# First full version of a two-layer cross-attention and mixture-of-experts kernel in raw Bass with hand-placed semaphores

A Trainium2 kernel in raw Bass, reviewed for correctness before it was run.

## The reference

~~~python
import numpy as np
import jax
import jax.numpy as jnp
def _softmax(x, axis=-1):
    return jax.nn.softmax(x, axis=axis)
def _gelu(x):
    return jax.nn.gelu(x, approximate=True)
def _silu(x):
    return jax.nn.silu(x)
def _sigmoid(x):
    return jax.nn.sigmoid(x)
def _layernorm(x, axis=-1, eps=1e-05):
    m = jnp.mean(x, axis=axis, keepdims=True)
    v = jnp.var(x, axis=axis, keepdims=True)
    return (x - m) / jnp.sqrt(v + eps)
def _scatter_add(tgt, idx, src, axis=0):
    return tgt.at[idx].add(src)
def _segment_sum(src, seg, n):
    return jax.ops.segment_sum(src, seg, n)
kernel_name = 'mk_xattn_ffn_d2_seqx_r4_332004'
def setup_inputs(seed: int=0):
    np.random.seed(seed)
    _w = jnp.asarray
    def _rec_inputs():
        import jax
        import jax.numpy as jnp
        _rk = jax.random.key(seed)
        x = -0.0002928 + 1 * jax.random.normal(jax.random.fold_in(_rk, 1), (2, 512, 256), jnp.float32)
        _lenS = 512 - jax.random.randint(jax.random.fold_in(_rk, 7), (2,), 0, max(1, 512 // 4) + 1, jnp.int32)
        _lenS2 = 1024 - jax.random.randint(jax.random.fold_in(_rk, 8), (2,), 0, max(1, 1024 // 4) + 1, jnp.int32)
        _ctx_1024P = jax.random.normal(jax.random.fold_in(_rk, 11), (2, 16, 256), jnp.float32)
        _ctx_1024c = jax.random.dirichlet(jax.random.fold_in(_rk, 511), 0.3 * jnp.ones((16,), jnp.float32), (2, 1024))
        _ctx_1024t = jnp.einsum('bsk,bkd->bsd', _ctx_1024c, _ctx_1024P)
        _ctx_1024t = _ctx_1024t * jax.lax.rsqrt(jnp.mean(jnp.square(_ctx_1024t)) + 1e-12) * 0.953939
        ctx_1024 = -1.39393e-06 + 0.999914 * (_ctx_1024t + 0.3 * jax.random.normal(jax.random.fold_in(_rk, 611), (2, 1024, 256), jnp.float32))
        _validS = jnp.arange(512)[None, :] < _lenS[:, None]
        _validS2 = jnp.arange(1024)[None, :] < _lenS2[:, None]
        _causal = jnp.tril(jnp.ones((512, 512), dtype=bool))
        mask_1x1xSxS2_ik0 = jnp.where(jnp.broadcast_to(_validS2[0:1, None, None, :], (1, 1, 512, 1024)), 0, 1).astype(jnp.int32)
        mask_BxSxS2_bk0 = jnp.logical_not(jnp.broadcast_to(_validS2[:, None, :], (2, 512, 1024)))
        return (x, ctx_1024, mask_1x1xSxS2_ik0, mask_BxSxS2_bk0)
    x, ctx_1024, mask_1x1xSxS2_ik0, mask_BxSxS2_bk0 = _rec_inputs()
    def _L0_xattn_setup():
        import jax, jax.numpy as jnp
        import numpy as np
        D_MODEL = 256
        NUM_HEADS = 16
        HEAD_DIM = D_MODEL // NUM_HEADS
        B, S = (2, 512)
        key = jax.random.key(seed)
        ks = jax.random.split(key, 12)
        s = 0.02
        inp = {'Q': jax.random.normal(ks[0], (B, S, D_MODEL), jnp.float32), 'K': jax.random.normal(ks[1], (B, S, D_MODEL), jnp.float32), 'V': jax.random.normal(ks[2], (B, S, D_MODEL), jnp.float32), 'mask': jnp.tril(jnp.ones((S, S), jnp.int32))[None, None, :, :], 'Wq': jax.random.normal(ks[3], (D_MODEL, D_MODEL), jnp.float32) * s, 'bq': jnp.zeros((D_MODEL,), jnp.float32), 'Wk': jax.random.normal(ks[4], (D_MODEL, D_MODEL), jnp.float32) * s, 'bk': jnp.zeros((D_MODEL,), jnp.float32), 'Wv': jax.random.normal(ks[5], (D_MODEL, D_MODEL), jnp.float32) * s, 'bv': jnp.zeros((D_MODEL,), jnp.float32), 'Wo': jax.random.normal(ks[6], (D_MODEL, D_MODEL), jnp.float32) * s, 'bo': jnp.zeros((D_MODEL,), jnp.float32)}
        return inp
    _L0_xattn_all = _L0_xattn_setup()
    _L0_xattn_in = {k: v for k, v in _L0_xattn_all.items() if k in ('Wq', 'bq', 'Wk', 'bk', 'Wv', 'bv', 'Wo', 'bo')}
    del _L0_xattn_all
    def _L0_ffn_setup():
        import jax, jax.numpy as jnp
        import numpy as np
        B, T, E, C, H, G = (2, 512, 8, 256, 512, 16)
        key = jax.random.key(seed)
        ks = jax.random.split(key, 7)
        return {'hidden_states': jax.random.normal(ks[0], (B, T, C), jnp.float32), 'w_red': jax.random.normal(ks[1], (C, G), jnp.float32) * 0.02, 'wg': jax.random.normal(ks[2], (E, G), jnp.float32), 'W1': jax.random.normal(ks[3], (E, C, H), jnp.float32) * 0.02, 'b1': jax.random.normal(ks[4], (E, H), jnp.float32) * 0.02, 'W2': jax.random.normal(ks[5], (E, H, C), jnp.float32) * 0.02, 'b2': jax.random.normal(ks[6], (E, C), jnp.float32) * 0.02}
    _L0_ffn_all = _L0_ffn_setup()
    _L0_ffn_in = {k: v for k, v in _L0_ffn_all.items() if k in ('w_red', 'wg', 'W1', 'b1', 'W2', 'b2')}
    del _L0_ffn_all
    def _L1_xattn_setup():
        import jax, jax.numpy as jnp
        import numpy as np
        EPS = 1e-05
        NEG_BIAS = -1000000000.0
        N_HEADS = 16
        def layer_norm(x, gamma, beta):
            mu = jnp.mean(x, axis=-1, keepdims=True)
            var = jnp.mean(jnp.square(x - mu), axis=-1, keepdims=True)
            return (x - mu) * jax.lax.rsqrt(var + EPS) * gamma + beta
        def split_heads(x, n_heads):
            b, s, d = x.shape
            return x.reshape(b, s, n_heads, d // n_heads).transpose(0, 2, 1, 3)
        key = jax.random.key(seed)
        ks = jax.random.split(key, 12)
        B, S, D = (2, 512, 256)
        inp = {'query_antecedent': jax.random.normal(ks[0], (B, S, D), jnp.float32), 'key_antecedent': jax.random.normal(ks[1], (B, S, D), jnp.float32), 'value_antecedent': jax.random.normal(ks[2], (B, S, D), jnp.float32), 'mask': jnp.tril(jnp.ones((S, S), jnp.bool_))[None].repeat(B, axis=0), 'Wq': jax.random.normal(ks[3], (D, D), jnp.float32) * (1.0 / np.sqrt(D)), 'Wk': jax.random.normal(ks[4], (D, D), jnp.float32) * (1.0 / np.sqrt(D)), 'Wv': jax.random.normal(ks[5], (D, D), jnp.float32) * (1.0 / np.sqrt(D)), 'gq': jnp.ones((D,), jnp.float32), 'bq': jnp.zeros((D,), jnp.float32), 'gk': jnp.ones((D,), jnp.float32), 'bk': jnp.zeros((D,), jnp.float32), 'gv': jnp.ones((D,), jnp.float32), 'bv': jnp.zeros((D,), jnp.float32)}
        return inp
    _L1_xattn_all = _L1_xattn_setup()
    _L1_xattn_in = {k: v for k, v in _L1_xattn_all.items() if k in ('Wq', 'Wk', 'Wv', 'gq', 'bq', 'gk', 'bk', 'gv', 'bv')}
    del _L1_xattn_all
    def _L1_ffn_setup():
        import jax, jax.numpy as jnp
        import numpy as np
        H, I, E_ROUTED, TOP_K = (256, 704, 7, 2)
        B, S = (4, 512)
        def _expert(h, g, u, d):
            return jnp.einsum('...i,hi->...h', jax.nn.silu(h @ g.T) * (h @ u.T), d)
        key = jax.random.key(seed)
        ks = jax.random.split(key, 10)
        sc = 0.02
        return {'x': jax.random.normal(ks[0], (B, S, H), dtype=jnp.float32), 'sg': jax.random.normal(ks[1], (I, H), dtype=jnp.float32) * sc, 'su': jax.random.normal(ks[2], (I, H), dtype=jnp.float32) * sc, 'sd': jax.random.normal(ks[3], (H, I), dtype=jnp.float32) * sc, 'rg': jax.random.normal(ks[4], (E_ROUTED, I, H), dtype=jnp.float32) * sc, 'ru': jax.random.normal(ks[5], (E_ROUTED, I, H), dtype=jnp.float32) * sc, 'rd': jax.random.normal(ks[6], (E_ROUTED, H, I), dtype=jnp.float32) * sc, 'wr': jax.random.normal(ks[7], (E_ROUTED, H), dtype=jnp.float32) * sc, 'rb': jnp.zeros((E_ROUTED,), dtype=jnp.float32)}
    _L1_ffn_all = _L1_ffn_setup()
    _L1_ffn_in = {k: v for k, v in _L1_ffn_all.items() if k in ('sg', 'su', 'sd', 'rg', 'ru', 'rd', 'wr', 'rb')}
    del _L1_ffn_all
    return {'x': x, 'ctx_1024': ctx_1024, 'mask_1x1xSxS2_ik0': mask_1x1xSxS2_ik0, 'mask_BxSxS2_bk0': mask_BxSxS2_bk0, 'L0_xattn_Wq': _L0_xattn_in['Wq'], 'L0_xattn_bq': _L0_xattn_in['bq'], 'L0_xattn_Wk': _L0_xattn_in['Wk'], 'L0_xattn_bk': _L0_xattn_in['bk'], 'L0_xattn_Wv': _L0_xattn_in['Wv'], 'L0_xattn_bv': _L0_xattn_in['bv'], 'L0_xattn_Wo': _L0_xattn_in['Wo'], 'L0_xattn_bo': _L0_xattn_in['bo'], 'L0_ffn_w_red': _L0_ffn_in['w_red'], 'L0_ffn_wg': _L0_ffn_in['wg'], 'L0_ffn_W1': _L0_ffn_in['W1'], 'L0_ffn_b1': _L0_ffn_in['b1'], 'L0_ffn_W2': _L0_ffn_in['W2'], 'L0_ffn_b2': _L0_ffn_in['b2'], 'L1_xattn_Wq': _L1_xattn_in['Wq'], 'L1_xattn_Wk': _L1_xattn_in['Wk'], 'L1_xattn_Wv': _L1_xattn_in['Wv'], 'L1_xattn_gq': _L1_xattn_in['gq'], 'L1_xattn_bq': _L1_xattn_in['bq'], 'L1_xattn_gk': _L1_xattn_in['gk'], 'L1_xattn_bk': _L1_xattn_in['bk'], 'L1_xattn_gv': _L1_xattn_in['gv'], 'L1_xattn_bv': _L1_xattn_in['bv'], 'L1_ffn_sg': _L1_ffn_in['sg'], 'L1_ffn_su': _L1_ffn_in['su'], 'L1_ffn_sd': _L1_ffn_in['sd'], 'L1_ffn_rg': _L1_ffn_in['rg'], 'L1_ffn_ru': _L1_ffn_in['ru'], 'L1_ffn_rd': _L1_ffn_in['rd'], 'L1_ffn_wr': _L1_ffn_in['wr'], 'L1_ffn_rb': _L1_ffn_in['rb']}
def reference(x, ctx_1024, mask_1x1xSxS2_ik0, mask_BxSxS2_bk0, L0_xattn_Wq, L0_xattn_bq, L0_xattn_Wk, L0_xattn_bk, L0_xattn_Wv, L0_xattn_bv, L0_xattn_Wo, L0_xattn_bo, L0_ffn_w_red, L0_ffn_wg, L0_ffn_W1, L0_ffn_b1, L0_ffn_W2, L0_ffn_b2, L1_xattn_Wq, L1_xattn_Wk, L1_xattn_Wv, L1_xattn_gq, L1_xattn_bq, L1_xattn_gk, L1_xattn_bk, L1_xattn_gv, L1_xattn_bv, L1_ffn_sg, L1_ffn_su, L1_ffn_sd, L1_ffn_rg, L1_ffn_ru, L1_ffn_rd, L1_ffn_wr, L1_ffn_rb):
    import jax
    import jax.numpy as jnp
    def _L0_xattn_ref(Q, K, V, mask, Wq, bq, Wk, bk, Wv, bv, Wo, bo):
        import jax, jax.numpy as jnp
        import numpy as np
        D_MODEL = 256
        NUM_HEADS = 16
        HEAD_DIM = D_MODEL // NUM_HEADS
        B, S = (2, 512)
        b, sq, _ = Q.shape
        sk = K.shape[1]
        q = Q @ Wq.T + bq
        k = K @ Wk.T + bk
        v = V @ Wv.T + bv
        q = q.reshape(b, sq, NUM_HEADS, HEAD_DIM).transpose(0, 2, 1, 3)
        k = k.reshape(b, sk, NUM_HEADS, HEAD_DIM).transpose(0, 2, 1, 3)
        v = v.reshape(b, sk, NUM_HEADS, HEAD_DIM).transpose(0, 2, 1, 3)
        scores = jnp.einsum('bhqd,bhkd->bhqk', q, k) / jnp.sqrt(jnp.asarray(HEAD_DIM, q.dtype))
        scores = jnp.where(mask == 0, jnp.asarray(-jnp.inf, scores.dtype), scores)
        attn = jax.nn.softmax(scores, axis=-1)
        out = jnp.einsum('bhqk,bhkd->bhqd', attn, v)
        out = out.transpose(0, 2, 1, 3).reshape(b, sq, D_MODEL)
        return out @ Wo.T + bo
    def _L0_ffn_ref(hidden_states, w_red, wg, W1, b1, W2, b2):
        import jax, jax.numpy as jnp
        import numpy as np
        B, T, E, C, H, G = (2, 512, 8, 256, 512, 16)
        b, t, c = hidden_states.shape
        x = hidden_states.reshape(-1, c)
        x_red = x @ w_red
        wg_n = wg / jnp.maximum(jnp.linalg.norm(wg, axis=1, keepdims=True), 0.0001)
        logits = x_red @ wg_n.T
        gates = jax.nn.softmax(logits, axis=1)
        scores = jnp.max(gates, axis=1)
        idx = jnp.argmax(gates, axis=1)
        h = jnp.einsum('nc,ech->neh', x, W1) + b1[None]
        h = jnp.take_along_axis(h, idx[:, None, None], axis=1)[:, 0, :]
        h = jax.nn.gelu(h, approximate=False)
        o = jnp.einsum('nh,ehc->nec', h, W2) + b2[None]
        o = jnp.take_along_axis(o, idx[:, None, None], axis=1)[:, 0, :]
        o = o * scores[:, None]
        return o.reshape(b, t, c)
    def _L1_xattn_ref(query_antecedent, key_antecedent, value_antecedent, mask, Wq, Wk, Wv, gq, bq, gk, bk, gv, bv):
        import jax, jax.numpy as jnp
        import numpy as np
        EPS = 1e-05
        NEG_BIAS = -1000000000.0
        N_HEADS = 16
        def layer_norm(x, gamma, beta):
            mu = jnp.mean(x, axis=-1, keepdims=True)
            var = jnp.mean(jnp.square(x - mu), axis=-1, keepdims=True)
            return (x - mu) * jax.lax.rsqrt(var + EPS) * gamma + beta
        def split_heads(x, n_heads):
            b, s, d = x.shape
            return x.reshape(b, s, n_heads, d // n_heads).transpose(0, 2, 1, 3)
        q = layer_norm(query_antecedent @ Wq, gq, bq)
        k = layer_norm(key_antecedent @ Wk, gk, bk)
        v = layer_norm(value_antecedent @ Wv, gv, bv)
        qh, kh, vh = (split_heads(t, N_HEADS) for t in (q, k, v))
        dk = qh.shape[-1]
        sim = jnp.einsum('bhqd,bhkd->bhqk', qh / jnp.sqrt(jnp.float32(dk)), kh)
        bias = NEG_BIAS * (~mask).astype(sim.dtype)[:, None]
        masked = sim + bias
        weights = jax.nn.softmax(masked, axis=-1)
        outh = jnp.einsum('bhqk,bhkd->bhqd', weights, vh)
        B, H, S, dh = outh.shape
        out = outh.transpose(0, 2, 1, 3).reshape(B, S, H * dh)
        return out
    def _L1_ffn_ref(x, sg, su, sd, rg, ru, rd, wr, rb):
        import jax, jax.numpy as jnp
        import numpy as np
        H, I, E_ROUTED, TOP_K = (256, 704, 7, 2)
        B, S = (4, 512)
        def _expert(h, g, u, d):
            return jnp.einsum('...i,hi->...h', jax.nn.silu(h @ g.T) * (h @ u.T), d)
        shared_out = _expert(x, sg, su, sd)
        logits = x @ wr.T + rb
        probs = jax.nn.softmax(logits, axis=-1)
        scores, idx = jax.lax.top_k(probs, TOP_K)
        scores = scores / scores.sum(axis=-1, keepdims=True)
        w = jnp.sum(scores[..., None] * jax.nn.one_hot(idx, E_ROUTED, dtype=x.dtype), axis=-2)
        out = shared_out
        for e in range(E_ROUTED):
            out = out + w[..., e:e + 1] * _expert(x, rg[e], ru[e], rd[e])
        return out
    x = x + _L0_xattn_ref(_layernorm(x, axis=-1), ctx_1024, ctx_1024, mask_1x1xSxS2_ik0, L0_xattn_Wq, L0_xattn_bq, L0_xattn_Wk, L0_xattn_bk, L0_xattn_Wv, L0_xattn_bv, L0_xattn_Wo, L0_xattn_bo)
    x = x + _L0_ffn_ref(_layernorm(x, axis=-1), L0_ffn_w_red, L0_ffn_wg, L0_ffn_W1, L0_ffn_b1, L0_ffn_W2, L0_ffn_b2)
    x = x + _L1_xattn_ref(_layernorm(x, axis=-1), ctx_1024, ctx_1024, mask_BxSxS2_bk0, L1_xattn_Wq, L1_xattn_Wk, L1_xattn_Wv, L1_xattn_gq, L1_xattn_bq, L1_xattn_gk, L1_xattn_bk, L1_xattn_gv, L1_xattn_bv)
    x = x + _L1_ffn_ref(_layernorm(x, axis=-1), L1_ffn_sg, L1_ffn_su, L1_ffn_sd, L1_ffn_rg, L1_ffn_ru, L1_ffn_rd, L1_ffn_wr, L1_ffn_rb)
    return x
_drawn_inputs = setup_inputs
def setup_inputs(seed=0):
    import zlib
    import numpy as np
    out = dict(_drawn_inputs(seed))
    spreads = {'L0_xattn_bq': (0.0, 0.8),
     'L0_xattn_bk': (0.0, 2.0),
     'L0_xattn_bv': (0.0, 0.289),
     'L0_xattn_bo': (0.0, 0.1),
     'L1_xattn_gq': (1.0, 0.2),
     'L1_xattn_bq': (0.0, 0.504),
     'L1_xattn_gk': (1.0, 0.2),
     'L1_xattn_bk': (0.0, 2.0),
     'L1_xattn_gv': (1.0, 0.2),
     'L1_xattn_bv': (0.0, 0.1),
     'L1_ffn_rb': (0.0, 0.8)}
    factors = {'L0_xattn_Wq': 8.0,
     'L0_xattn_Wk': 8.0,
     'L0_ffn_w_red': 4.377,
     'L0_ffn_wg': 4.445,
     'L0_ffn_W1': 4.387,
     'L0_ffn_b1': 8.0,
     'L0_ffn_W2': 4.249,
     'L0_ffn_b2': 8.0,
     'L1_ffn_rg': 3.326,
     'L1_ffn_ru': 3.286,
     'L1_ffn_rd': 3.285,
     'L1_ffn_wr': 4.074,
     'L1_ffn_sg': 3.188,
     'L1_ffn_su': 2.946,
     'L1_ffn_sd': 2.91}
    for name, (base, spread) in spreads.items():
        noise = np.random.default_rng([zlib.crc32(name.encode()), seed]).standard_normal(out[name].shape)
        drawn = base * np.exp(spread * noise) if base else spread * noise
        out[name] = jnp.asarray(drawn.astype(out[name].dtype))
    for name, factor in factors.items():
        out[name] = (out[name] * factor).astype(out[name].dtype)
    return out
~~~

## The kernel

A first version; none has passed the check yet.

The kernel runs both layers (layer norm, 16-head cross-attention over a 1024-row context, then an eight-expert FFN) with the residual `X` kept in SBUF throughout. Attention scores keep near-fp32 accuracy by splitting q and k into three bf16 parts, stacked through DRAM scratch into one 96-row contraction. The FFN computes all experts densely, weights them by a gate, and prefetches the next expert's weights into the other of two slots that alias `QS` and `KS`. Every compute instruction increments its engine's semaphore (on TensorE only the last matmul or transpose of each group), each named DMA stream has its own, and `wait` emits only waits not already covered.

~~~python
from contextlib import ExitStack
import concourse.bass as bass
from concourse import mybir
F32 = mybir.dt.float32
BF16 = mybir.dt.bfloat16
I32 = mybir.dt.int32
U8 = mybir.dt.uint8
ALU = mybir.AluOpType
ACT = mybir.ActivationFunctionType
AX = mybir.AxisListType.X
D = 256
H = 16
HD = 16
NB = 2
S = 512
SK = 1024
NT = NB * S // 128
VW = HD + 1
E0, F0 = 8, 512
E1, F1 = 8, 704
NJ1 = 6
EPS = 1e-5
Q_PART = (0, 0, 0, 1, 1, 2)
K_PART = (0, 1, 2, 0, 1, 0)
NSTACK = 16 * len(Q_PART)
def build(nc, A, out):
    ctx = ExitStack()
    pe, dve, act, pool, sp = nc.tensor, nc.vector, nc.scalar, nc.gpsimd, nc.sync
    def sem(name):
        return ctx.enter_context(nc.semaphore(name))
    own = {id(pe): sem("s_pe"), id(dve): sem("s_dve"), id(act): sem("s_act"), id(pool): sem("s_pool")}
    count = {}
    seen = {}
    def inc(ins, s, n=1):
        ins.then_inc(s, n)
        count[id(s)] = count.get(id(s), 0) + n
        return (s, count[id(s)])
    def wait(eng, *tokens):
        for t in tokens:
            if t is None:
                continue
            if isinstance(t, list):
                wait(eng, *t)
                continue
            s, v = t
            if seen.get((id(eng), id(s)), 0) < v:
                eng.wait_ge(s, v)
                seen[(id(eng), id(s))] = v
    def done(eng, ins):
        return inc(ins, own[id(eng)])
    def V(ins):
        return done(dve, ins)
    def C(ins):
        return done(act, ins)
    def M(ins):
        return done(pe, ins)
    def G(ins):
        return done(pool, ins)
    def sb(name, shape, dt):
        return ctx.enter_context(nc.sbuf_tensor(name, shape, dt))
    dsem = {}
    def dma(eng, name, dst, src, **kw):
        if name not in dsem:
            dsem[name] = sem("d_" + name)
        return inc(eng.dma_start(dst, src, **kw), dsem[name], 16)
    X = sb("X", [128, NT, D], F32)
    XN = sb("XN", [128, NT, D], F32)
    XT = sb("XT", [128, 2, NT * 128], F32)
    CT = sb("CT", [128, 2, NB * SK], F32)
    FE = sb("FE", [128, 2, 1024], F32)
    SP = sb("SP", [128, 3, 2, 1024], BF16)
    QS = sb("QS", [128, H, NB * S], BF16)
    KS = sb("KS", [128, H, SK], BF16)
    VV = sb("VV", [128, 8, H, VW], F32)
    MV = sb("MV", [128, 16, 2], F32)
    ST = sb("ST", [128, 16, 6], F32)
    NW = sb("NW", [128, 5, 16], F32)
    ident = sb("ident", [128, 128], F32)
    WP = sb("WP", [128, 4, 2, D], F32)
    BC = sb("BC", [128, 8, D], F32)
    bcol = sb("bcol", [128, 2, 2], F32)
    SM = sb("SM", [128, 2, SK], F32)
    MB = sb("MB", [128, SK], F32)
    MI = sb("MI", [128, SK], I32)
    MU = MI[:, 0:SK // 4].bitcast(U8)
    mx = sb("mx", [128, 2, H], F32)
    nmx = sb("nmx", [128, H], F32)
    okr = sb("okr", [128, H], F32)
    rl = sb("rl", [128, H], F32)
    ACC = sb("ACC", [128, NT, D], F32)
    HB = sb("HB", [128, 2, F1], F32)
    HT = sb("HT", [128, 2, NJ1, 128], F32)
    WU = QS[:, :, :].rearrange("p h n -> p (h n)").bitcast(F32)[:, 0:8 * F1].rearrange("p (s k n) -> p s k n", s=2, k=2)
    WD = KS[:, :, :].rearrange("p h n -> p (h n)").bitcast(F32)[:, 0:2 * NJ1 * D].rearrange("p (s k n) -> p s k n", s=2, k=NJ1)
    B1 = sb("B1", [128, 2, F0], F32)
    B2 = sb("B2", [128, 2, D], F32)
    iota_e = sb("iota_e", [128, E0], F32)
    LG = sb("LG", [128, NT, E0], F32)
    R1 = sb("R1", [128, NT, E0], F32)
    R2 = sb("R2", [128, NT, E0], F32)
    OH = sb("OH", [128, 2, NT, E0], F32)
    GW = sb("GW", [128, NT, E0], F32)
    rs = sb("rs", [128, 6, NT], F32)
    wred = sb("wred", [128, 2, 16], F32)
    wr = sb("wr", [128, 2, E1 - 1], F32)
    rbb = sb("rbb", [128, E1 - 1], F32)
    xrT = sb("xrT", [16, NB * S], F32)
    wg = sb("wg", [8, 16], F32)
    wgs = sb("wgs", [8, 8], F32)
    wgn = sb("wgn", [8, 16], F32)
    wgT = sb("wgT", [16, 8], F32)
    PS = ctx.enter_context(nc.psum_tensor("PS", [128, 8, 512], F32))
    sd_q = nc.dram_tensor("scratch_q", [3, D, 1024], BF16).ap()
    sd_k = nc.dram_tensor("scratch_k", [3, D, 1024], BF16).ap()
    PT = AT = PV_T = None
    rel = [None] * 8
    def bb(ap, n):
        return ap.unsqueeze(2).to_broadcast([ap.shape[0], ap.shape[1], n])
    t_x = dma(sp, "x", X[:, :, :], A["x"].rearrange("(t p) c -> p t c", p=128))
    t_ct = dma(act, "ct", CT[:, :, :], A["ctxT"].rearrange("(k p) n -> p k n", p=128))
    def row_bc(ap):
        return ap.rearrange("(a n) -> a n", a=1).to_broadcast([128, ap.shape[0]])
    def load_proj(l, after):
        wait(pool, after)
        t = None
        for i, n in enumerate(["WqT", "WkT", "WvT", "WoT"] if l == 0 else ["Wq", "Wk", "Wv"]):
            t = dma(pool, "wp", WP[:, i, :, :], A[f"L{l}_xattn_{n}"].rearrange("(k p) n -> p k n", p=128))
        if l == 0:
            for i, n in enumerate(["bq", "bk"]):
                t = dma(pool, "wp", bcol[:, i, :], A[f"L0_xattn_{n}"].rearrange("(k p) -> p k", p=128), allow_slow_non_contiguous=True)
            for i, n in enumerate(["bv", "bo"]):
                t = dma(pool, "wp", BC[:, i, :], row_bc(A[f"L0_xattn_{n}"]))
        else:
            for i, n in enumerate(["gq", "bq", "gk", "bk", "gv", "bv"]):
                t = dma(pool, "wp", BC[:, i, :], row_bc(A[f"L1_xattn_{n}"]))
        return t
    t_wp = load_proj(0, None)
    t_small = [
        dma(pool, "small", wred[:, :, :], A["L0_ffn_w_red"].rearrange("(k p) g -> p k g", p=128)),
        dma(pool, "small", wg[:, :], A["L0_ffn_wg"]),
        dma(pool, "small", wr[:, :, :], A["L1_ffn_wrT"].rearrange("(k p) g -> p k g", p=128), allow_slow_non_contiguous=True),
        dma(pool, "small", rbb[:, :], row_bc(A["L1_ffn_rb"])),
    ]
    t_id0 = G(pool.memset(ident[:, :], 0.0))
    wait(pool, t_id0)
    t_id = G(pool.affine_select(out=ident[:, :], in_=ident[:, :], compare_op=ALU.not_equal, fill=1.0, base=0,
                                pattern=[[-1, 128]], channel_multiplier=1))
    t_iota = G(pool.iota(iota_e[:, :], pattern=[[1, E0]], base=0, channel_multiplier=0,
                         allow_small_or_imprecise_dtypes=True))
    t_ones = V(dve.memset(VV[:, :, :, HD:VW], 1.0))
    def rsqrt(n, t_var, var, eps):
        a, b, y, t = (NW[:, i, 0:n] for i in range(4))
        wait(dve, t_var)
        V(dve.tensor_scalar(a, var, eps, -0.5, ALU.add, ALU.mult))
        wait(dve, V(dve.tensor_scalar(b, var, eps, None, ALU.add)))
        wait(dve, V(dve.tensor_scalar(y.bitcast(I32), b.bitcast(I32), -0.5, float(0x5F3759DF), ALU.mult, ALU.add)))
        for _ in range(4):
            wait(dve, V(dve.tensor_tensor(t, y, y, ALU.mult)))
            wait(dve, V(dve.tensor_tensor(t, t, a, ALU.mult)))
            last = V(dve.scalar_tensor_tensor(y, t, 1.5, y, ALU.add, ALU.mult))
            wait(dve, last)
        return y, last
    def layernorm(srcs, dsts, t_src):
        n = len(srcs)
        wait(dve, t_src)
        for i, s in enumerate(srcs):
            t = V(dve.bn_stats(ST[:, i, :], s))
        wait(dve, t)
        for i in range(n):
            t = V(dve.bn_aggr(MV[:, i, :], ST[:, i, :]))
        y, _ = rsqrt(n, t, MV[:, 0:n, 1], EPS)
        toks = []
        for i, (s, d) in enumerate(zip(srcs, dsts)):
            toks.append(V(dve.tensor_scalar(d, s, MV[:, i, 0:1], y[:, i:i + 1], ALU.subtract, ALU.mult)))
        return toks
    state = {"alt": 0}
    def evac(dst, src, t):
        state["alt"] ^= 1
        if state["alt"]:
            wait(act, t)
            return C(act.activation(dst, src, ACT.Copy))
        wait(dve, t)
        return V(dve.tensor_copy(dst, src))
    def transpose_blocks(src_of, ntile, dstT, toks, bank0=0):
        outs = []
        for t in range(ntile):
            bk = bank0 + t % 2
            wait(pe, t_id, toks[t], rel[bk])
            for k in range(2):
                m = pe.transpose(PS[:, bk, k * 128:(k + 1) * 128], src_of(t)[:, k * 128:(k + 1) * 128], ident[:, :])
            tk = M(m)
            rel[bk] = evac(dstT[:, :, t * 128:(t + 1) * 128], PS[:, bk, 0:256].rearrange("p (k n) -> p k n", k=2), tk)
            outs.append(rel[bk])
        return outs
    def split_store(n, t_f, sd, dst, parts):
        wait(dve, t_f)
        wait(dve, state.get("sp_free"))
        f = FE[:, :, 0:n]
        t = V(dve.tensor_copy(SP[:, 0, :, 0:n], f))
        wait(dve, t)
        t = V(dve.tensor_tensor(f, f, SP[:, 0, :, 0:n], ALU.subtract))
        wait(dve, t)
        t = V(dve.tensor_copy(SP[:, 1, :, 0:n], f))
        wait(dve, t)
        t = V(dve.tensor_tensor(f, f, SP[:, 1, :, 0:n], ALU.subtract))
        wait(dve, t)
        t = V(dve.tensor_copy(SP[:, 2, :, 0:n], f))
        state["fe_free"] = t
        wait(sp, t)
        for s in range(3):
            tw = dma(sp, "split_out", sd[s].rearrange("(k p) n -> p k n", p=128)[:, :, 0:n], SP[:, s, :, 0:n])
        state["sp_free"] = tw
        wait(sp, tw)
        wait(sp, state.get("stack_free"))
        for i, s in enumerate(parts):
            td = dma(sp, "stack_in", dst[16 * i:16 * i + 16, :, 0:n],
                     sd[s].rearrange("(h d) n -> d h n", d=HD)[:, :, 0:n])
        return td
    def proj_T(i, src, n, bias, scale, t_src):
        toks = []
        for fb in range(2):
            for c in range(0, n, 512):
                bk = 2 + (fb * (n // 512) + c // 512) % 2
                wait(pe, t_wp, t_src, rel[bk])
                for k in range(2):
                    m = pe.matmul(PS[:, bk, :], WP[:, i, k, fb * 128:(fb + 1) * 128], src[:, k, c:c + 512],
                                  start=(k == 0), stop=(k == 1))
                tk = M(m)
                wait(dve, tk, state.get("fe_free"))
                rel[bk] = V(dve.tensor_scalar(FE[:, fb, c:c + 512], PS[:, bk, :], bias[:, fb:fb + 1], scale,
                                              ALU.add, ALU.mult))
                toks.append(rel[bk])
        return toks
    def proj_rows(i, src, cols, bank, t_src):
        wait(pe, t_wp, t_src, rel[bank])
        for j, c in enumerate(cols):
            for k in range(2):
                m = pe.matmul(PS[:, bank, j * 256:(j + 1) * 256], src[:, k, c:c + 128], WP[:, i, k, :],
                              start=(k == 0), stop=(k == 1))
        return M(m)
    def norm_proj(i, g, src, cols, dsts, t_src):
        toks = []
        for c in range(0, len(cols), 4):
            part = cols[c:c + 4]
            tks = [proj_rows(i, src, part[0:2], 4, t_src), proj_rows(i, src, part[2:4], 5, t_src)]
            srcs = [PS[:, 4 + j // 2, (j % 2) * 256:(j % 2 + 1) * 256] for j in range(4)]
            tn = layernorm(srcs, [XN[:, j, :] for j in range(4)], tks)
            rel[4] = rel[5] = tn[-1]
            wait(dve, tn[-1])
            for j in range(4):
                t1 = V(dve.tensor_tensor(XN[:, j, :], XN[:, j, :], BC[:, g, :], ALU.mult))
            wait(dve, t1)
            for j in range(4):
                wait(dve, state.get("nd_free"))
                toks.append(V(dve.tensor_tensor(dsts(c + j), XN[:, j, :] if i != 2 else XN[:, j, :].rearrange("p (h d) -> p h d", d=HD),
                                                BC[:, g + 1, :] if i != 2 else BC[:, g + 1, :].rearrange("p (h d) -> p h d", d=HD), ALU.add)))
        return toks
    def attention(l, t_in):
        nonlocal t_wp
        toks = layernorm([X[:, t, :] for t in range(NT)], [XN[:, t, :] for t in range(NT)], t_in)
        t_xt = transpose_blocks(lambda t: XN[:, t, :], NT, XT, toks)
        if l == 0:
            t_f = proj_T(0, XT, 1024, bcol[:, 0, :], 0.25, t_xt)
        else:
            tq = norm_proj(0, 0, XT, [128 * t for t in range(NT)], lambda j: ACC[:, j, :], t_xt)
            wait(act, state.get("fe_free"))
            wait(dve, state.get("fe_free"))
            t_f = transpose_blocks(lambda t: ACC[:, t, :], NT, FE, tq)
            wait(dve, t_f)
            t_f = V(dve.tensor_scalar(FE[:, :, :], FE[:, :, :], 0.25, None, ALU.mult))
        t_qs = split_store(1024, t_f, sd_q, QS, Q_PART)
        state["stack_free"] = None
        it = 0
        pv_last = None
        for b in range(NB):
            cols = [b * SK + 128 * k for k in range(8)]
            wait(pe, t_ct)
            if l == 0:
                t_f = proj_T(1, CT[:, :, b * SK:(b + 1) * SK], SK, bcol[:, 1, :], 1.0, t_ct)
            else:
                tq = norm_proj(1, 2, CT, cols, lambda j: ACC[:, j, :], t_ct)
                wait(act, state.get("fe_free"))
                wait(dve, state.get("fe_free"))
                t_f = transpose_blocks(lambda t: ACC[:, t, :], NT, FE, tq)
            t_ks = split_store(SK, t_f, sd_k, KS, K_PART)
            if l == 0:
                for c in range(0, 8, 2):
                    tk = proj_rows(2, CT, cols[c:c + 2], 4 + c // 2 % 2, t_ct)
                    wait(dve, tk, t_ones, pv_last)
                    for j in range(2):
                        t_v = V(dve.tensor_tensor(VV[:, c + j, :, 0:HD],
                                                  PS[:, 4 + c // 2 % 2, j * 256:(j + 1) * 256].rearrange("p (h d) -> p h d", d=HD),
                                                  BC[:, 0, :].rearrange("p (h d) -> p h d", d=HD), ALU.add))
                    rel[4 + c // 2 % 2] = t_v
            else:
                state["nd_free"] = pv_last
                t_v = norm_proj(2, 4, CT, cols, lambda j: VV[:, j, :, 0:HD], t_ct)[-1]
                state["nd_free"] = None
            for qb in range(4):
                t = b * 4 + qb
                if l == 0:
                    wait(sp, state.get("mi_free"))
                    t_m = dma(sp, "mask", MI[:, :], A["mask0"][qb * 128:(qb + 1) * 128, :])
                    msrc, mval = MI[:, :], -3.0e38
                else:
                    wait(sp, state.get("mi_free"))
                    t_m = dma(sp, "mask", MU, A["mask1"][b, qb * 128:(qb + 1) * 128, :])
                    msrc, mval = MU, -1.0e9
                wait(dve, t_m, state.get("mb_free"))
                t_mb = V(dve.tensor_scalar(MB[:, :], msrc, 0.0, mval, ALU.is_equal, ALU.mult))
                state["mi_free"] = t_mb
                t_exp = [None, None]
                prev = None
                def finish(h, p, t_e):
                    wait(pe, t_e, t_v)
                    for half in range(2):
                        bk = 4 + half
                        wait(pe, rel[bk])
                        for j in range(4):
                            kb = half * 4 + j
                            m = pe.transpose(PS[:, bk, j * 128:(j + 1) * 128], SM[:, p, kb * 128:(kb + 1) * 128], ident[:, :])
                        tk = M(m)
                        wait(act, state.get("pt_free"))
                        wait(dve, state.get("pt_free"))
                        rel[bk] = evac(HTv[:, half * 512:(half + 1) * 512], PS[:, bk, :], tk)
                    wait(pe, rel[4], rel[5], rel[6] if h == 0 else None)
                    for kb in range(8):
                        m = pe.matmul(PS[:, 6, h * VW:(h + 1) * VW], HTv[:, kb * 128:(kb + 1) * 128],
                                      VV[:, kb, h, :], start=(kb == 0), stop=(kb == 7))
                    state["pt_free"] = M(m)
                    return state["pt_free"]
                HTv = HT[:, :, :, :].rearrange("p a j n -> p (a j n)")
                for h in range(H):
                    p = h % 2
                    for half in range(2):
                        bk = 2 * p + half
                        wait(pe, t_qs, t_ks, rel[bk])
                        m = pe.matmul(PS[:, bk, :], QS[0:NSTACK, h, t * 128:(t + 1) * 128],
                                      KS[0:NSTACK, h, half * 512:(half + 1) * 512], start=True, stop=True)
                    tk = M(m)
                    wait(dve, tk, t_mb, state.get(("sm", p)))
                    wait(dve, state.get("mx_free"))
                    t_s = V(dve.tensor_tensor_reduce(out=SM[:, p, :], in0=PS[:, 2 * p:2 * p + 2, :].rearrange("p a n -> p (a n)"),
                                                     in1=MB[:, :], scale=1.0, scalar=-3.4e38, op0=ALU.add, op1=ALU.max,
                                                     accum_out=mx[:, 0, h:h + 1]))
                    rel[2 * p] = rel[2 * p + 1] = t_s
                    state["mb_free"] = t_s
                    wait(dve, t_s)
                    t_n = V(dve.tensor_scalar(nmx[:, h:h + 1], mx[:, 0, h:h + 1], -1.0, None, ALU.mult))
                    wait(act, t_s, t_n)
                    t_e = C(act.activation(SM[:, p, :], SM[:, p, :], ACT.Exp, bias=nmx[:, h:h + 1]))
                    if prev is not None:
                        state[("sm", 1 - p)] = finish(h - 1, 1 - p, prev)
                    prev = t_e
                state[("sm", 1)] = finish(H - 1, 1, prev)
                pv_last = state[("sm", 1)]
                state["mx_free"] = t_e
                wait(dve, pv_last)
                o = PS[:, 6, 0:H * VW].rearrange("p (h v) -> p h v", v=VW)
                if l == 0:
                    V(dve.tensor_scalar(okr[:, :], mx[:, 0, :], -1.0e38, None, ALU.is_gt))
                    wait(dve, V(dve.tensor_copy(rl[:, :], o[:, :, HD])))
                    wait(dve, V(dve.tensor_tensor(rl[:, :], rl[:, :], okr[:, :], ALU.mult)))
                else:
                    wait(dve, V(dve.tensor_copy(rl[:, :], o[:, :, HD])))
                wait(dve, V(dve.reciprocal(rl[:, :], rl[:, :])))
                t_o = V(dve.tensor_tensor(ACC[:, t, :].rearrange("p (h d) -> p h d", d=HD), o[:, :, 0:HD],
                                          bb(rl[:, :], HD), ALU.mult))
                rel[6] = t_o
                if l == 1:
                    wait(dve, t_o)
                    t_out = V(dve.tensor_tensor(X[:, t, :], X[:, t, :], ACC[:, t, :], ALU.add))
            state["stack_free"] = pv_last
        if l == 0:
            t_ot = transpose_blocks(lambda t: ACC[:, t, :], NT, XT, [t_o] * NT)
            for t in range(NT):
                tk = proj_rows(3, XT, [t * 128], 4 + t % 2, t_ot)
                wait(dve, tk)
                t1 = V(dve.tensor_tensor(ACC[:, t, :], PS[:, 4 + t % 2, 0:256], BC[:, 1, :], ALU.add))
                rel[4 + t % 2] = t1
                wait(dve, t1)
                t_out = V(dve.tensor_tensor(X[:, t, :], X[:, t, :], ACC[:, t, :], ALU.add))
        state["stack_free"] = None
        t_wp_free = [t_out, pv_last]
        if l == 0:
            t_wp = load_proj(1, t_wp_free)
        return [t_out, pv_last]
    def first_max(P, n, oh, mrow, idx, t_p):
        wait(dve, t_p)
        wait(dve, V(dve.tensor_reduce(mrow, P, AX, ALU.max)))
        r2 = R2[:, :, 0:n]
        wait(dve, V(dve.tensor_tensor(r2, P, bb(mrow, n), ALU.not_equal)))
        io = iota_e[:, 0:n].unsqueeze(1).to_broadcast([128, NT, n])
        wait(dve, t_iota)
        wait(dve, V(dve.scalar_tensor_tensor(r2, r2, 100.0, io, ALU.mult, ALU.add)))
        wait(dve, V(dve.tensor_reduce(idx, r2, AX, ALU.min)))
        t = V(dve.tensor_tensor(oh, r2, bb(idx, n), ALU.is_equal))
        wait(dve, t)
        return t
    def softmax_rows(n, t_l):
        lg, p = LG[:, :, 0:n], R1[:, :, 0:n]
        wait(dve, t_l)
        wait(dve, V(dve.tensor_reduce(rs[:, 0, :], lg, AX, ALU.max)))
        t = V(dve.tensor_tensor(lg, lg, bb(rs[:, 0, :], n), ALU.subtract))
        wait(act, t)
        wait(dve, C(act.activation(p, lg, ACT.Exp)))
        wait(dve, V(dve.tensor_reduce(rs[:, 1, :], p, AX, ALU.add)))
        wait(dve, V(dve.reciprocal(rs[:, 2, :], rs[:, 1, :])))
        wait(dve, V(dve.tensor_tensor(p, p, bb(rs[:, 2, :], n), ALU.mult)))
        return p
    def gates0(t_xt):
        wait(dve, t_small)
        wait(dve, V(dve.tensor_tensor(wgn[:, :], wg[:, :], wg[:, :], ALU.mult)))
        wait(dve, V(dve.tensor_reduce(wgs[:, 0:1], wgn[:, :], AX, ALU.add)))
        wait(dve, V(dve.tensor_scalar(wgs[:, 1:2], wgs[:, 0:1], 1e-8, None, ALU.max)))
        wait(dve, V(dve.tensor_scalar(wgs[:, 2:3].bitcast(I32), wgs[:, 1:2].bitcast(I32), -0.5, float(0x5F3759DF), ALU.mult, ALU.add)))
        for _ in range(4):
            wait(dve, V(dve.tensor_tensor(wgs[:, 3:4], wgs[:, 2:3], wgs[:, 2:3], ALU.mult)))
            wait(dve, V(dve.tensor_tensor(wgs[:, 3:4], wgs[:, 3:4], wgs[:, 1:2], ALU.mult)))
            wait(dve, V(dve.tensor_scalar(wgs[:, 3:4], wgs[:, 3:4], -0.5, 1.5, ALU.mult, ALU.add)))
            wait(dve, V(dve.tensor_tensor(wgs[:, 2:3], wgs[:, 2:3], wgs[:, 3:4], ALU.mult)))
        t = V(dve.tensor_scalar(wgn[:, :], wg[:, :], wgs[:, 2:3], None, ALU.mult))
        wait(pe, t, t_id, rel[0])
        tk = M(pe.transpose(PS[0:16, 0, 0:8], wgn[:, :], ident[0:8, 0:8]))
        wait(dve, tk)
        rel[0] = V(dve.tensor_copy(wgT[:, :], PS[0:16, 0, 0:8]))
        for c in range(2):
            wait(pe, t_xt, rel[1], t_small)
            for k in range(2):
                m = pe.matmul(PS[0:16, 1, :], wred[:, k, :], XT[:, k, c * 512:(c + 1) * 512], start=(k == 0), stop=(k == 1))
            wait(dve, M(m))
            rel[1] = V(dve.tensor_copy(xrT[:, c * 512:(c + 1) * 512], PS[0:16, 1, :]))
        wait(pe, rel[0], rel[1])
        for t in range(NT):
            m = pe.matmul(PS[:, 0, t * 8:(t + 1) * 8], xrT[:, t * 128:(t + 1) * 128], wgT[:, :], start=True, stop=True)
        wait(dve, M(m))
        rel[0] = V(dve.tensor_copy(LG[:, :, :], PS[:, 0, 0:64].rearrange("p (t e) -> p t e", e=8)))
        p = softmax_rows(E0, rel[0])
        first_max(p, E0, OH[:, 0, :, :], rs[:, 3, :], rs[:, 4, :], None)
        return V(dve.tensor_tensor(GW[:, :, :], OH[:, 0, :, :], bb(rs[:, 3, :], E0), ALU.mult))
    def gates1(t_xt):
        n = E1 - 1
        wait(pe, t_xt, rel[0], t_small)
        for t in range(NT):
            for k in range(2):
                m = pe.matmul(PS[:, 0, t * 8:t * 8 + n], XT[:, k, t * 128:(t + 1) * 128], wr[:, k, :],
                              start=(k == 0), stop=(k == 1))
        wait(dve, M(m), t_small)
        rel[0] = V(dve.tensor_tensor(LG[:, :, 0:n], PS[:, 0, 0:64].rearrange("p (t e) -> p t e", e=8)[:, :, 0:n],
                                     rbb[:, :].unsqueeze(1).to_broadcast([128, NT, n]), ALU.add))
        p = softmax_rows(n, rel[0])
        o1, o2 = OH[:, 0, :, 0:n], OH[:, 1, :, 0:n]
        first_max(p, n, o1, rs[:, 3, :], rs[:, 5, :], None)
        p2 = LG[:, :, 0:n]
        wait(dve, V(dve.scalar_tensor_tensor(p2, o1, -4.0, p, ALU.mult, ALU.add)))
        first_max(p2, n, o2, rs[:, 4, :], rs[:, 5, :], None)
        wait(dve, V(dve.tensor_tensor(rs[:, 0, :], rs[:, 3, :], rs[:, 4, :], ALU.add)))
        wait(dve, V(dve.reciprocal(rs[:, 0, :], rs[:, 0, :])))
        wait(dve, V(dve.tensor_tensor(o1, o1, o2, ALU.add)))
        wait(dve, V(dve.tensor_tensor(p, p, bb(rs[:, 0, :], n), ALU.mult)))
        return V(dve.tensor_tensor(GW[:, :, 1:E1], p, o1, ALU.mult))
    def ffn(l, t_in):
        nh = F0 if l == 0 else F1
        nj = nh // 128 + (nh % 128 > 0)
        ne = 8
        t_w = {}
        up_done, down_done = {}, {}
        def load(e):
            s = e % 2
            wait(sp, up_done.get(e - 2), down_done.get(e - 2), t_in if e < 2 else None)
            if l == 0:
                dma(sp, "w", WU[:, s, :, 0:F0], A["L0_ffn_W1"][e].rearrange("(k p) n -> p k n", p=128))
                dma(sp, "w", WD[:, s, 0:nj, :], A["L0_ffn_W2"][e].rearrange("(k p) n -> p k n", p=128))
                dma(sp, "w", B1[:, s, :], row_bc(A["L0_ffn_b1"][e]))
                t_w[e] = dma(sp, "w", B2[:, s, :], row_bc(A["L0_ffn_b2"][e]))
            else:
                g, u, d = ((A["sgT"], A["suT"], A["sdT"]) if e == 0 else
                           (A["rgT"][e - 1], A["ruT"][e - 1], A["rdT"][e - 1]))
                dma(sp, "w", WU[:, s, :, 0:F1], g.rearrange("(k p) n -> p k n", p=128))
                dma(sp, "w", WU[:, s, :, F1:2 * F1], u.rearrange("(k p) n -> p k n", p=128))
                dma(sp, "w", WD[:, s, 0:5, :], d[0:640, :].rearrange("(k p) n -> p k n", p=128))
                t_w[e] = dma(sp, "w", WD[0:64, s, 5, :], d[640:704, :])
        load(0)
        toks = layernorm([X[:, t, :] for t in range(NT)], [XN[:, t, :] for t in range(NT)], t_in)
        t_xt = transpose_blocks(lambda t: XN[:, t, :], NT, XT, toks)
        t_g = gates0(t_xt) if l == 0 else gates1(t_xt)
        items = [(e, t) for e in range(ne) for t in range(NT)]
        ht_free = [None, None]
        hb_free = [None, None]
        t_acc = [None]
        def up0(i, e, t):
            s, bk, p = e % 2, i % 2, i % 2
            wait(pe, t_xt, t_w[e], rel[bk])
            for k in range(2):
                m = pe.matmul(PS[:, bk, :], XT[:, k, t * 128:(t + 1) * 128], WU[:, s, k, 0:F0], start=(k == 0), stop=(k == 1))
            tk = M(m)
            wait(dve, tk, hb_free[p], t_w[e])
            t1 = V(dve.tensor_tensor(HB[:, p, 0:F0], PS[:, bk, :], B1[:, s, :], ALU.add))
            rel[bk] = t1
            wait(act, t1)
            return tk, C(act.activation(HB[:, p, 0:F0], HB[:, p, 0:F0], ACT.Gelu))
        def up1(i, e, t, which):
            s, p = e % 2, i % 2
            b0 = 2 * which
            wait(pe, t_xt, t_w[e], rel[b0], rel[b0 + 1])
            for half in range(2):
                for k in range(2):
                    m = pe.matmul(PS[:, b0 + half, 0:352], XT[:, k, t * 128:(t + 1) * 128],
                                  WU[:, s, k, which * F1 + half * 352:which * F1 + (half + 1) * 352],
                                  start=(k == 0), stop=(k == 1))
            tk = M(m)
            hb = HB[:, p, :].rearrange("p (a n) -> p a n", a=2)
            if which == 0:
                wait(act, tk, hb_free[p])
                tc = C(act.activation(hb, PS[:, 0:2, 0:352], ACT.Silu))
                rel[0] = rel[1] = tc
                return tk, tc
            wait(dve, tk, state["silu"])
            tc = V(dve.tensor_tensor(hb, hb, PS[:, 2:4, 0:352], ALU.mult))
            rel[2] = rel[3] = tc
            return tk, tc
        def turn(i, t_h):
            p = i % 2
            rows = [min(128, nh - 128 * j) for j in range(nj)]
            wait(pe, t_h, rel[4], rel[5])
            for j in range(nj):
                m = pe.transpose(PS[0:rows[j], 4 + j // 4, (j % 4) * 128:(j % 4 + 1) * 128],
                                 HB[:, p, j * 128:j * 128 + rows[j]], ident[:, :])
            tk = M(m)
            hb_free[p] = tk
            wait(act, tk, ht_free[p])
            ta = C(act.activation(HT[:, p, 0:4, :].rearrange("p j n -> p (j n)"), PS[:, 4, :], ACT.Copy))
            rel[4] = ta
            if nj > 4:
                wait(dve, tk, ht_free[p])
                tb = V(dve.tensor_copy(HT[:, p, 4, :], PS[:, 5, 0:128]))
                tb = V(dve.tensor_copy(HT[0:64, p, 5, :], PS[0:64, 5, 128:256]))
                rel[5] = tb
                return [ta, tb]
            return [ta]
        def down(i, e, t, t_h):
            s, p = e % 2, i % 2
            bk = 6 + i % 2
            wait(pe, t_h, rel[bk], t_w[e])
            for j in range(nj):
                r = min(128, nh - 128 * j)
                m = pe.matmul(PS[:, bk, 0:D], HT[0:r, p, j, :], WD[0:r, s, j, :], start=(j == 0), stop=(j == nj - 1))
            tk = M(m)
            ht_free[p] = tk
            wait(dve, tk, t_g)
            if l == 0:
                t1 = V(dve.tensor_tensor(ACC[:, t, :], PS[:, bk, 0:D], B2[:, s, :], ALU.add))
                rel[bk] = t1
                wait(dve, t1)
                t_acc[0] = V(dve.scalar_tensor_tensor(X[:, t, :], ACC[:, t, :], GW[:, t, e:e + 1], X[:, t, :], ALU.mult, ALU.add))
                return [tk, t_acc[0]]
            if e == 0:
                t_acc[0] = V(dve.tensor_tensor(X[:, t, :], PS[:, bk, 0:D], X[:, t, :], ALU.add))
            else:
                t_acc[0] = V(dve.scalar_tensor_tensor(X[:, t, :], PS[:, bk, 0:D], GW[:, t, e:e + 1], X[:, t, :], ALU.mult, ALU.add))
            rel[bk] = t_acc[0]
            return [tk, t_acc[0]]
        wait(dve, toks[-1])
        prev = None
        for i, (e, t) in enumerate(items):
            if t == 0 and e + 1 < ne:
                load(e + 1)
            if l == 0:
                tk, th = up0(i, e, t)
                if prev:
                    tt = turn(i - 1, prev[2])
            else:
                tk, tsil = up1(i, e, t, 0)
                state["silu"] = tsil
                if prev:
                    tt = turn(i - 1, prev[2])
                tk, th = up1(i, e, t, 1)
            up_done[e] = tk
            if prev:
                down_done[prev[0]] = down(i - 1, prev[0], prev[1], tt)
            prev = (e, t, th)
        tt = turn(i, prev[2])
        down(i, prev[0], prev[1], tt)
        return [t_acc[0], ht_free[0], ht_free[1]]
    t = attention(0, t_x)
    t = ffn(0, t)
    t = attention(1, t)
    t = ffn(1, t)
    wait(sp, t)
    t = dma(sp, "out", out.rearrange("(t p) c -> p t c", p=128), X[:, :, :])
    wait(sp, t)
    ctx.close()
def laid_out(i, np):
    c = np.ascontiguousarray
    a = {
        "x": c(i["x"]).reshape(NB * S, D),
        "ctxT": c(i["ctx_1024"].transpose(2, 0, 1)).reshape(D, NB * SK),
        "mask0": c(i["mask_1x1xSxS2_ik0"]).reshape(S, SK),
        "mask1": c(i["mask_BxSxS2_bk0"]).view(np.uint8),
    }
    for n in ("Wq", "Wk", "Wv", "Wo"):
        a[f"L0_xattn_{n}T"] = c(i[f"L0_xattn_{n}"].T)
    for n in ("L0_xattn_bq", "L0_xattn_bk", "L0_xattn_bv", "L0_xattn_bo", "L0_ffn_w_red", "L0_ffn_wg", "L0_ffn_W1",
              "L0_ffn_b1", "L0_ffn_W2", "L0_ffn_b2", "L1_xattn_Wq", "L1_xattn_Wk", "L1_xattn_Wv", "L1_xattn_gq",
              "L1_xattn_bq", "L1_xattn_gk", "L1_xattn_bk", "L1_xattn_gv", "L1_xattn_bv", "L1_ffn_rb"):
        a[n] = c(i[n])
    a["L1_ffn_wrT"] = c(i["L1_ffn_wr"].T)
    for n in ("sg", "su", "sd"):
        a[n + "T"] = c(i["L1_ffn_" + n].T)
    for n in ("rg", "ru", "rd"):
        a[n + "T"] = c(i["L1_ffn_" + n].transpose(0, 2, 1))
    return a
def kernel(**inputs):
    import numpy as np
    import concourse.bacc as bacc
    from concourse.bass_utils import run_bass_kernel_spmd
    nc = bacc.Bacc("TRN2", target_bir_lowering=False, num_devices=1)
    arrays = laid_out({k: np.asarray(v) for k, v in inputs.items()}, np)
    aps = {n: nc.dram_tensor("in_" + n, v.shape, mybir.dt.from_np(v.dtype), kind="ExternalInput").ap()
           for n, v in arrays.items()}
    out = nc.dram_tensor("out", [NB * S, D], F32, kind="ExternalOutput").ap()
    build(nc, aps, out)
    r = run_bass_kernel_spmd(nc, [{"in_" + n: v for n, v in arrays.items()}], core_ids=[0])
    return r.results[0]["out"].reshape(NB, S, D)
~~~

## The check

The check is the build for the chip, then a run in the instruction-level simulator with its race detector on. The run must end, and the outputs must be finite and agree with the reference within bounds. The ways it can end:

A. it passes
B. a data race: two accesses to the same memory (SBUF, PSUM or DRAM) that nothing orders, a PSUM bank conflict among them
C. a semaphore race: a wait that different increments can meet, or an increment or clear that is not ordered with a wait and can change what the wait sees
D. deadlock or hang: instructions wait on each other for ever, whether the build finds the cycle, the simulator stops, or the run times out
E. NaN or inf turns up in an output or on the way
F. wrong values: finite, but they differ from the reference by more than the check allows
G. a read of memory that was never written or still holds another tile's data, or an access out of bounds
H. the build refuses the kernel: no space, an operand or instruction that the hardware rules do not allow, or a check of the builder such as low-precision accumulation
I. the chip stops the program with an error

## The review, before the run

**Space and build.** The SBUF tensors total about 202,500 bytes per partition, under the roughly 208 KiB usable. `PS` fills all eight banks. `WU` needs 5632 fp32 of the 8192 in `QS`, and `WD` needs 3072 of those in `KS`. No VectorE instruction takes two PSUM inputs, and every matmul output fits a bank. Positional signatures such as `tensor_reduce(mrow, P, AX, ALU.max)` cannot be confirmed by reading.

**Deadlock.** Every wait names a token created earlier in emission order, so no cycle can form.

**PSUM.** Each bank is written after `rel[bk]` and read after a PE token. Accumulation groups in one bank run one after another (`PS[:, 6, h * VW:(h + 1) * VW]`). Safe.

**Attention buffers.**
- `SM` is guarded by `("sm", p)`, `HTv` by `pt_free`, `VV` by `pv_last`, and `nmx` by `mx_free`.
- `FE` is guarded by `fe_free`, `SP` by `sp_free`, and `KS` by `stack_free`.
- DRAM scratch is read only after `wait(sp, tw)`.
- `bcol` and `BC` reach VectorE through PE's wait on `t_wp`.

**Numerics.** Both masks keep positions where the mask is nonzero, as the reference does. The 0.25 scale, the first-index argmax, the top-2 renormalisation and the four-step Newton rsqrt agree with the reference. Partial tiles (64 rows of block 5) are read only where written.

**DMA semaphores.** Engine semaphores rise in program order, so their counts are unambiguous. DMA completions are not FIFO per issuing engine: the Trainium skill's "DMA: Bandwidth & Descriptors" says DMAs in flight on one semaphore can fill each other's count. Three streams break that rule.
- `stack_in`: the Q split issues six DMAs (to 96). `split_store` returns `td` without SP waiting on it, and the K split issues six more (to 192). `wait(pe, t_qs, t_ks, rel[bk])` then waits for 96 and for 192. No edge orders K's increments after Q's, so either set can meet the wait for 96. The 192 wait still protects the data, but the first wait is ambiguous. This comes in the first attention.
- `small`: `wait(dve, t_small)` waits for 16, 32, 48 and 64 on four unordered DMAs, so any of them can meet the first.
- `w`: `load(0)` ends at 64, and `load(1)` is issued at item 0 without waiting for it. `wait(pe, t_xt, t_w[e], rel[bk])` for expert 0 waits for 64 with 128 in flight. Here no later wait repairs it before expert 0's weights are read.

`mask`, `split_out` and `wp` are sound: each is waited at its full total, with nothing later in flight.

**Weight-slot reuse.** `load(e + 1)` runs at the top of item (e, 0) and waits on `up_done.get(e - 2), down_done.get(e - 2)` in its own numbering. At i = 8, `load(2)` overwrites slot 0. By then `down_done[0]` holds the token of item 6, because `down` lags one item. Item 7's down is emitted later in that iteration and reads `WD[:, 0]` and `B2[:, 0]`, with nothing ordering it before the DMA. That is a true write-after-read race, repeated at every later slot reuse. `WU` is covered by `up_done`, and `B1` by the DVE order behind `t_acc`.

**Least trusted place.** DMA streams that share a semaphore while several groups are in flight, first `stack_in` and then `w`. The `WD`/`B2` slot race comes next. A detector that treats same-queue DMAs as ordered would pass the shared counts and stop at that slot race. One that does not would stop at a semaphore wait, which comes much earlier in the run.

Chances: A 3%, B 35%, C 46%, D 1%, E 1%, F 4%, G 1%, H 8%, I 1%.

Forecast: C.

## The result

The version failed with a semaphore race.

~~~text
SemaphoreRace: DVE (I-4810) waits for semaphore $107 d_small >= 16, which can be met by Pool (I-59) (incremented it to 16) and also by Pool (I-62) (incremented it to 64): on hardware the wait may pass after either.
~~~

## The repair

A later version passed the same check. Against the failing version:

~~~diff
--- before.py
+++ after.py
@@ -145,6 +145,7 @@
     wait(pool, t_id0)
     t_id = G(pool.affine_select(out=ident[:, :], in_=ident[:, :], compare_op=ALU.not_equal, fill=1.0, base=0,
                                 pattern=[[-1, 128]], channel_multiplier=1))
+    t_small = t_small[-1]
     t_iota = G(pool.iota(iota_e[:, :], pattern=[[1, E0]], base=0, channel_multiplier=0,
                          allow_small_or_imprecise_dtypes=True))
     t_ones = V(dve.memset(VV[:, :, :, HD:VW], 1.0))
@@ -469,17 +470,17 @@
             s = e % 2
             wait(sp, up_done.get(e - 2), down_done.get(e - 2), t_in if e < 2 else None)
             if l == 0:
-                dma(sp, "w", WU[:, s, :, 0:F0], A["L0_ffn_W1"][e].rearrange("(k p) n -> p k n", p=128))
-                dma(sp, "w", WD[:, s, 0:nj, :], A["L0_ffn_W2"][e].rearrange("(k p) n -> p k n", p=128))
-                dma(sp, "w", B1[:, s, :], row_bc(A["L0_ffn_b1"][e]))
-                t_w[e] = dma(sp, "w", B2[:, s, :], row_bc(A["L0_ffn_b2"][e]))
+                dma(sp, f"w{s}", WU[:, s, :, 0:F0], A["L0_ffn_W1"][e].rearrange("(k p) n -> p k n", p=128))
+                dma(sp, f"w{s}", WD[:, s, 0:nj, :], A["L0_ffn_W2"][e].rearrange("(k p) n -> p k n", p=128))
+                dma(sp, f"w{s}", B1[:, s, :], row_bc(A["L0_ffn_b1"][e]))
+                t_w[e] = dma(sp, f"w{s}", B2[:, s, :], row_bc(A["L0_ffn_b2"][e]))
             else:
                 g, u, d = ((A["sgT"], A["suT"], A["sdT"]) if e == 0 else
                            (A["rgT"][e - 1], A["ruT"][e - 1], A["rdT"][e - 1]))
-                dma(sp, "w", WU[:, s, :, 0:F1], g.rearrange("(k p) n -> p k n", p=128))
-                dma(sp, "w", WU[:, s, :, F1:2 * F1], u.rearrange("(k p) n -> p k n", p=128))
-                dma(sp, "w", WD[:, s, 0:5, :], d[0:640, :].rearrange("(k p) n -> p k n", p=128))
-                t_w[e] = dma(sp, "w", WD[0:64, s, 5, :], d[640:704, :])
+                dma(sp, f"w{s}", WU[:, s, :, 0:F1], g.rearrange("(k p) n -> p k n", p=128))
+                dma(sp, f"w{s}", WU[:, s, :, F1:2 * F1], u.rearrange("(k p) n -> p k n", p=128))
+                dma(sp, f"w{s}", WD[:, s, 0:5, :], d[0:640, :].rearrange("(k p) n -> p k n", p=128))
+                t_w[e] = dma(sp, f"w{s}", WD[0:64, s, 5, :], d[640:704, :])
         load(0)
         toks = layernorm([X[:, t, :] for t in range(NT)], [XN[:, t, :] for t in range(NT)], t_in)
         t_xt = transpose_blocks(lambda t: XN[:, t, :], NT, XT, toks)
@@ -563,7 +564,7 @@
         wait(dve, toks[-1])
         prev = None
         for i, (e, t) in enumerate(items):
-            if t == 0 and e + 1 < ne:
+            if t == 1 and e + 1 < ne:
                 load(e + 1)
             if l == 0:
                 tk, th = up0(i, e, t)
~~~

## Which parts matter

Each of these was run through the same check:

- only the part of the repair at lines 148 to 148 (from `t_iota = G(pool.iota(iota_e[:, :], pattern=[[1, E0]], base=0, channel_`) of the failing version: failed with a semaphore race ("SemaphoreRace: PE (I-4906) waits for semaphore $111 d_w >= 64, which can be met by SP (I-4706) (incremented it to 16), SP (I-4707) (incremented it to 32), SP (I-4708) (incremented it to 48), SP (I-4709) (incremented it to 64) and also by SP (I-4901) (incremented it to 80), SP (I-4902) (incremented it to 96), SP (I-4903) (incremented it to 112), SP (I-4904) (incremented it to 128): on hardware the wait may pass after either.")
- the repair without its part at lines 472 to 475 (from `dma(sp, "w", WU[:, s, :, 0:F0], A["L0_ffn_W1"][e].rearrange("(k p) n -`) of the failing version: failed with a semaphore race ("SemaphoreRace: PE (I-4902) waits for semaphore $111 d_w >= 64, which can be met by SP (I-4706) (incremented it to 16), SP (I-4707) (incremented it to 32), SP (I-4708) (incremented it to 48), SP (I-4709) (incremented it to 64) and also by SP (I-4910) (incremented it to 80), SP (I-4911) (incremented it to 96), SP (I-4912) (incremented it to 112), SP (I-4913) (incremented it to 128): on hardware the wait may pass after either.")
- the repair without its part at lines 479 to 482 (from `dma(sp, "w", WU[:, s, :, 0:F1], g.rearrange("(k p) n -> p k n", p=128)`) of the failing version: failed with a semaphore race ("SemaphoreRace: PE (I-11782) waits for semaphore $113 d_w >= 64, which can be met by SP (I-11615) (incremented it to 16), SP (I-11616) (incremented it to 32), SP (I-11617) (incremented it to 48), SP (I-11618) (incremented it to 64) and also by SP (I-11796) (incremented it to 80), SP (I-11797) (incremented it to 96), SP (I-11798) (incremented it to 112), SP (I-11799) (incremented it to 128): on hardware the wait may pass after either.")
- the repair without its part at lines 566 to 566 (from `if t == 0 and e + 1 < ne:`) of the failing version: failed with a data race ("RaceCondition: Single-core race (core 0) / READ(KS) without proper synchronization with prior op WRITE(KS) that updates d_w0 to 96, but this READ only waited on d_w0 >= 64. The prior op is SDMA packets on HWDGE queue of SP (qSPDynamicHW) engines 0,1,2,3,4,5,6,7,8,9,10,11,12,13,14,15 (#45 on engine 0). / Prior Instruction I-5078 :  SP DMACopy out=[dt.float32@KS_set:[[8192, 128], [256, 4], [1, 256]]] in=[dt.float32@in_L0_ffn_W2_set+262144:[[256, 128], [32768, 4], [1, 256]]] queue=qSPDynamicHW mode=Copy oob_is_err=True cce_op=AluOpType.bypass single_packet=")
- only the part of the repair at lines 472 to 475 (from `dma(sp, "w", WU[:, s, :, 0:F0], A["L0_ffn_W1"][e].rearrange("(k p) n -`) of the failing version: failed with a semaphore race, as before
- only the part of the repair at lines 479 to 482 (from `dma(sp, "w", WU[:, s, :, 0:F1], g.rearrange("(k p) n -> p k n", p=128)`) of the failing version: failed with a semaphore race, as before

## Why

**The fault.** `t_small` is a list of four tokens. All four `dma(pool, "small", ...)` calls count on one semaphore, so the tokens are 16, 32, 48 and 64. Pool issues them back to back with no wait between them.

`wait` walks a list and emits one `wait_ge` per new value. The first use is `wait(dve, t_small)` at the top of `gates0`, which therefore emits waits for 16, 32, 48 and 64.

The author's bookkeeping pairs 16 with the first transfer, the one into `wred`. Nothing orders the four completions, so the increment of another transfer can bring the count to 16. The tool names Pool (I-59), the first transfer, and Pool (I-62), the last, as able to meet `d_small >= 16`. It does not say why the two between them are not listed.

**What removes the message.** `t_small = t_small[-1]` leaves only the token for 64. That count needs the full increment of all four transfers, so only one state can meet it. Applied alone, this line ends the `d_small` message, and the check moves on to `d_w >= 64`.

The change protects no additional read. The wait for 64 already stood after the other three and before the first read of `wg`. On each engine that waits on `t_small` (VectorE and PE), the line drops three waits that could not tell the transfers apart.

**The second semaphore fault, `d_w`.** `load(0)` brings the count to 64. `load(1)` waits only for `t_in`, since `up_done.get(-1)` and `down_done.get(-1)` are both `None`. SP can therefore issue it at once, and eight transfers can be in flight on one semaphore. PE's wait for 64 can be met partly by expert 1's increments (80 to 128 in the message).

No later wait makes up for this before expert 0's weights are read. The names `f"w{s}"` cure it: each slot has its own count, and the next load into a slot waits on work that had itself waited for the previous total. Leaving out the layer 0 half or the layer 1 half brings `d_w >= 64` back in that layer, so both are needed. Moving the load to `t == 1` does not order this, as the run without the layer 0 half shows.

**The third fault, a data race.** `down` lags one item. At item 8 (`e` = 1, `t` = 0), `load(2)` is emitted before item 7's `down`, so `down_done[0]` still holds item 6's token. `load(2)` may overwrite `WD` slot 0 while item 7 has yet to read it.

The run without the `t == 1` line reports this race. A write of `KS` that brings `d_w0` to 96 is not ordered with a read that waited only for 64. The source offset 262144 is 2 × 512 × 256, which is expert 2, and 96 is the second transfer of that load. With `t == 1` the load is emitted at item 9, after `down_done[0]` holds item 7's token. That is a cure.

Every line of the repair has a task. Only the `t_small` line concerns the reported message.

**Not settled.** `stack_in` also carries groups with no direct wait on the one before (Q's and the first K's, awaited at 96 and 192 in the first attention), and the repaired version passes with it unchanged. A likely reason is that K's `split_out` follows Q's `stack_in` on SP's queue, and `wait(sp, tw)` waits for it before K's `stack_in` is issued. By the shapes, both streams use all 16 DMA engines. The Trainium skill's "DMA: Bandwidth & Descriptors" says a semaphore increment lands only after every earlier write from that engine, so Q's increments would have landed by then. No run isolates this.

## On a chip

The reported `d_small` wait would do no harm by the code, because the wait for 64 follows before any of the four buffers is read. The `d_w` fault behind it could: the Trainium skill's "DMA: Bandwidth & Descriptors" reports stale data observed on trn2 in one test program when two DMAs in flight shared a semaphore. The late read of `WD` can also take the weights of the next expert loaded into that slot (expert 2's for expert 0's last item), which rests on the code and on the run without the `t == 1` line.

## The review in hindsight

The letter was right. The deciding step was to treat DMA completions as unordered and then list the streams that are awaited at partial counts. The `small` bullet, "waits for 16, 32, 48 and 64 on four unordered DMAs, so any of them can meet the first", is the reported fault. The `w` bullet and the slot race at i = 8 were both confirmed by the runs of parts.

There is one real flaw. The review put `stack_in` first with "No edge orders K's increments after Q's". The check reported `d_small` instead, and the repaired version passes with `stack_in` unchanged.

That step looked only for a direct wait on `td`. It did not follow `split_store` through its second call. There SP waits on `tw`, for transfers queued behind Q's `stack_in`, before it issues K's. The review quoted `wait(sp, tw)` itself, but only as protection for the DRAM scratch.

## What to carry to other kernels

When several DMAs share one semaphore, check that each wait's count is the total of every transfer that can have been issued when the wait runs, including one emitted later in the code on an engine that can run ahead, unless the counted increments must have landed before that later transfer is issued. A partial count does not name a transfer, and a list of tokens on one DMA semaphore can expand into just such waits. For double-buffered loads, give each slot its own semaphore, as the page "DMA: Bandwidth & Descriptors" advises. In a software pipeline, check that the "done" token a refill waits on is already that of the slot's last reader when the refill is emitted; a stage that lags one item can leave it one item short.
